# A change to a kernel

A Trainium2 kernel in raw Bass. Each change is traced through the code before it is run; then its result is given, and at the end why.

## The inputs

The reference program's inputs, by name, type and shape:

~~~text
x: float32 [4096, 128]
adj: float32 [4096, 4096]
L0_gnn_W_proj: float32 [128, 128]
L0_gnn_b_proj: float32 [128]
L0_gnn_W_gcn: float32 [128, 128]
L0_gnn_b_gcn: float32 [128]
L0_ffn_Wg: float32 [8, 128]
L0_ffn_bg: float32 [8]
L0_ffn_W1: float32 [8, 512, 128]
L0_ffn_b1: float32 [8, 512]
L0_ffn_W2: float32 [8, 128, 512]
L0_ffn_b2: float32 [8, 128]
~~~

## The kernel

This version passes the check below. Parts that the changes do not touch are left out, as marked.

~~~python
import numpy as np
import concourse.bass as bass
from concourse import mybir
from contextlib import ExitStack
P = 128
IW = 512
CK = 4
WS = 128.0
WX = 16.0
ROW = 130
TS = 256
def gnn_moe_layer(nc, x, adj_tiles, adj_rows, w_proj, b_proj, w_gcn, b_gcn,
                  w_gate, b_gate, w1, b1, w2, b2, out):
    fp32, bf16, fp16, i32 = mybir.dt.float32, mybir.dt.bfloat16, mybir.dt.float16, mybir.dt.int32
    ALU, ACT, AX = mybir.AluOpType, mybir.ActivationFunctionType, mybir.AxisListType
    N, D = x.shape
    C = N // P
    TOPK = 350
    EPS = 1e-5
    E, H = b2.shape[0], w1.shape[2]
    HB = H // P
    NB = N // IW
    NK = C // CK
    NBUF = 4
    R = 4
    SEG = P // R
    STEPS = 15
    SUB = IW // P
    PIECES = [(0, CK), (CK, 3 * CK), (3 * CK, C)]
    XG = 4
    Q = 2 * SUB
    RS = N + TS
    NT = 2 * N // TS + E - 1
    NX = 8
    F0 = 15
    NG = (NT - F0) // NX
    AHEAD = 2
    NTA = NT + AHEAD
    PW = 512
    NPC = E * H // PW
    WAT = [1 + i for i in range(2 * NPC)]
    NCH = NB * NK
    ORDER = list(range(1, NB // 2 + 1)) + [0] + list(range(NB // 2 + 1, NB))
    START = [19, 27, 35, 43, 47, 51, 58, 65]
    AT_ADD, AT_NORM, AT_TURN, AT_COPY, AT_GATE = 1, 2, 3, 3, 4
    AT_CHOOSE, AT_SECOND, AT_EXP, AT_PLACE, AT_PROB, AT_ASSIGN = 4, 5, 5, 6, 6, 6
    LATER = [0] * NB
    OUT = 1
    FIX = NK + OUT + 2
    STEP0 = FIX + 7
    TIE = STEP0 + STEPS
    END = START[-1] + 10
    NOWHERE = 1 << 20
    xs = nc.dram_tensor("routed_rows", (E * RS + TS, ROW), fp32).ap()
    ys = nc.dram_tensor("expert_rows", (2 * N, D), fp32).ap()
    ctx = ExitStack()
    with ctx:
        ctx.enter_context(nc.allow_low_precision(reason="counts of at most 128 are exact"))
        def sb(name, shape, dt=fp32):
            return ctx.enter_context(nc.sbuf_tensor(name, shape, dt))
        def sem(name):
            return ctx.enter_context(nc.semaphore(name))
        xres = sb("xres", [P, C, D])
        g_sb = sb("g_sb", [P, C, D])
        feat_t = sb("feat_t", [P, N])
        w1h, w1l = sb("w1h", [P, E, H], fp16), sb("w1l", [P, E, H], fp16)
        w2h, w2l = sb("w2h", [P, E, HB, D], fp16), sb("w2l", [P, E, HB, D], fp16)
        wstage = sb("wstage", [P, 4, PW])
        abuf = sb("abuf", [P, NBUF, CK, IW])
        tbuf = sb("tbuf", [P, NBUF, CK, IW])
        marks = sb("marks", [P, 2, CK, IW], bf16)
        aug = sb("aug", [P, 2, 2, SUB, ROW])
        xnt = sb("xnt", [P, IW])
        t_flat = tbuf[:, :, :, :].rearrange("p a b c -> p (a b c)")
        xnorm_t = feat_t
        aug_flat = aug[:, :, :, :, :].rearrange("p a b c d -> p (a b c d)")
        h2t = aug_flat[:, 0:2 * IW].rearrange("p (a i) -> p a i", a=2)
        a_flat = abuf[:, :, :, :].rearrange("p a b c -> p (a b c)")
        xld = a_flat[:, 0:NX * 2 * ROW].rearrange("p (n s w) -> p n s w", n=NX, s=2)
        ysb = a_flat[:, 2560:2560 + NX * TS].rearrange("p (n s d) -> p n s d", n=NX, s=2)
        yin = t_flat.rearrange("p (g k c d) -> p g k c d", g=NK, k=2, d=D)
        t_half = t_flat[:, 5632:8192].bitcast(fp16)
        hh = t_half[:, 0:2 * HB * TS].rearrange("p (q h s) -> p q h s", q=2, h=HB)
        hl = t_half[:, 2 * HB * TS:4 * HB * TS].rearrange("p (q h s) -> p q h s", q=2, h=HB)
        xhl = t_half[:, 4 * HB * TS:4 * HB * TS + 4 * TS].rearrange("p (q v s) -> p q v s", q=2, v=2)
        ident = sb("ident", [P, P])
        ident_h = sb("ident_h", [P, P], fp16)
        fold = sb("fold", [P, P])
        nrm = sb("nrm", [P, SUB, D])
        xnorm = [v.rearrange("p (c d) -> p c d", d=D)
                 for v in (nrm[:, :, :].rearrange("p c d -> p (c d)"), xnt[:, :],
                           aug_flat[:, 2 * IW:3 * IW], aug_flat[:, 3 * IW:4 * IW])]
        ones_f = sb("ones_f", [P, P])
        ones_bf = sb("ones_bf", [P, P], bf16)
        before = sb("before", [P, P], bf16)
        same_row = sb("same_row", [P, P], bf16)
        before_row = sb("before_row", [P, P], bf16)
        ones_h = sb("ones_h", [P, P], fp16)
        wp_sb = sb("wp_sb", [P, D])
        wg_sb = sb("wg_sb", [P, D])
# ... lines 101 to 105 left out
        b1_f = sb("b1_f", [E * HB, P])
        b1_h = sb("b1_h", [E * HB, 2, P], fp16)
        b2_f = sb("b2_f", [2, E, D])
        b2_h = sb("b2_h", [2, E, D], fp16)
        b2_hl = sb("b2_hl", [P, E, D], fp16)
        pidx = sb("pidx", [P, 1], i32)
        is_p1 = sb("is_p1", [2, 1])
        is_p0 = sb("is_p0", [2, 1])
        stats = sb("stats", [P, C, 6])
        mean = sb("mean", [P, C])
        var = sb("var", [P, C])
        rstd = sb("rstd", [P, C])
        tmp = sb("tmp", [P, C])
        rowid = sb("rowid", [P, C], i32)
        rowidf = sb("rowidf", [P, C])
# ... lines 121 to 145 left out
        pair = sb("pair", [P, 2], bf16)
        need = sb("need", [P, 1])
        fixrow = sb("fixrow", [P, D])
        fixed = sb("fixed", [P, R])
# ... lines 150 to 180 left out
        bank = [ctx.enter_context(nc.psum_tensor(f"bank{i}", [P, 512], fp32)) for i in range(8)]
# ... lines 182 to 191 left out
        ps_fixt = bank[7][:, 384:384 + P]
        ps_xt = [bank[4 + q][:, 0:TS].bitcast(fp16) for q in range(2)]
        s_x = [sem(f"s_xpiece{i}") for i in range(len(PIECES))]
        s_w = sem("s_w")
# ... lines 196 to 202 left out
        s_b1row = sem("s_b1row")
        s_one = sem("s_one")
        s_const = sem("s_const")
        s_ident = sem("s_ident")
# ... lines 207 to 252 left out
        class RouteSems:
            def __init__(self, v):
                self.r1 = sem("s_r1" + v)
                self.x2 = sem("s_x2" + v)
                self.st = sem("s_st" + v)
                self.ns = sem("s_ns" + v)
                self.xn = sem("s_xn" + v)
                self.r2 = sem("s_r2" + v)
                self.xt = sem("s_xt" + v)
                self.cut = sem("s_cut" + v)
                self.ax = sem("s_ax" + v)
                self.r3 = sem("s_r3" + v)
# ... lines 265 to 270 left out
                self.sl = sem("s_sl" + v)
                self.scat = [sem(f"s_scat{i}" + v) for i in range(2)]
        early, general = RoundSems("_early"), RoundSems("_general")
        routed, rerouted = RouteSems(""), RouteSems("_again")
        fixed_early = sem("s_fixed_early")
        s_padb = sem("s_padb")
        s_padr = sem("s_padr")
# ... lines 278 to 291 left out
        def fetch_rows(eng, f, r):
            eng.wait_ge(f.ids, r + 1)
            eng.sem_inc(s_spare, 1)
            for q in range(R):
                row = eng.value_load(ids[0:1, q:q + 1], min_val=0, max_val=N - 1)
                eng.dma_start(rowval[q * SEG:(q + 1) * SEG, :], adj_rows[bass.ds(row, 1), :]
                              .rearrange("o (s f) -> s (o f)", s=SEG)).then_inc(f.rows, 16)
        def load_experts(nc, eng, t, n):
            return nc.values_load_multi_w_load_instructions(
                tile_ei[0:1, bass.ds(t, n)], engines=[eng.engine], min_val=0, max_val=E - 1,
                skip_runtime_bounds_check_because="tile_ei is min(count, E - 1) of nonnegative counts")[1]
        def read_redo(eng):
            eng.wait_ge(s_redo, 1)
            eng.sem_inc(s_spare, 1)
            return eng.value_load(redo_i[0:1, 0:1], min_val=0, max_val=N)
        def read_rounds(eng):
            eng.wait_ge(s_nr, 1)
            eng.sem_inc(s_spare, 1)
            return eng.value_load(nrounds[0:1, 0:1], min_val=1, max_val=N // R)
        def norm_scale(eng, link, c0, n, fused=True):
            st, mn, vr, rs, tp = (a[:, c0:c0 + n] for a in (stats, mean, var, rstd, tmp))
            eng.tensor_tensor(mn, st[:, :, 1], st[:, :, 4], ALU.add)
            eng.tensor_tensor(vr, st[:, :, 2], st[:, :, 5], ALU.add)
            link(eng.tensor_tensor(tp, st[:, :, 1], st[:, :, 4], ALU.subtract))
            eng.tensor_scalar(mn, mn, 0.5, None, ALU.mult)
            eng.tensor_scalar(vr, vr, 1.0 / D, EPS, ALU.mult, ALU.add)
            if fused:
                link(eng.scalar_tensor_tensor(tp, tp, 0.25, tp, ALU.mult, ALU.mult))
            else:
                link(eng.tensor_tensor(tp, tp, tp, ALU.mult))
                link(eng.tensor_scalar(tp, tp, 0.25, None, ALU.mult))
            link(eng.tensor_tensor(vr, vr, tp, ALU.add))
            link(eng.tensor_scalar(rs.bitcast(i32), vr.bitcast(i32), -0.5, float(0x5F3759DF), ALU.mult, ALU.add))
            link(eng.tensor_scalar(vr, vr, -0.5, None, ALU.mult))
            for step in range(3):
                link(eng.tensor_tensor(tp, rs, rs, ALU.mult))
                link(eng.tensor_tensor(tp, tp, vr, ALU.mult))
                if fused:
                    last = eng.scalar_tensor_tensor(rs, tp, 1.5, rs, ALU.add, ALU.mult)
                else:
                    link(eng.tensor_scalar(tp, tp, 1.5, None, ALU.add))
                    last = eng.tensor_tensor(rs, rs, tp, ALU.mult)
                if step < 2:
                    link(last)
            return last
        block = ctx.enter_context(nc.Block())
        @block.sync
        def _(sp):
            def load_x(i):
                c0, c1 = PIECES[i]
                sp.dma_start(xres[:, c0:c1, :], x[c0 * P:c1 * P, :].rearrange("(c p) d -> p c d", p=P)
                             ).then_inc(s_x[i], 16)
            load_x(0)
            load_x(1)
            for n in range(NCH):
                if n >= NBUF:
                    sp.wait_ge(s_sq, n - NBUF + 1)
                    sp.wait_ge(s_raw, n - NBUF + 1)
                sp.dma_start(abuf[:, n % NBUF, :, :], adj_tiles[n // NK, n % NK, :, :, :]).then_inc(s_a[n % NBUF], 16)
                if n == 0:
                    load_x(2)
            sp.wait_ge(s_padb, 1)
            sp.dma_start(xs[E * RS:E * RS + TS, :].rearrange("(s p) w -> p s w", p=P), pad[:, :, :]
                         ).then_inc(s_pads, 16)
            redo = read_redo(sp)
            with sp.If(redo > 0):
                sp.wait_ge(routed.xn, NB)
                sp.dma_start(xres[:, :, :], x.rearrange("(c p) d -> p c d", p=P)).then_inc(s_xre, 16)
                sp.wait_ge(s_key, 1)
                sp.dma_start(keyrow.rearrange("o (p t) -> o p t", p=P),
# ... lines 362 to 365 left out
                for i in range(2):
                    sp.wait_ge(rerouted.scat[i], NB // 2 * Q * 16)
            sp.wait_ge(s_padr, 1)
            for e in range(E):
                row = sp.value_load(pad_i[0:1, e:e + 1], min_val=0, max_val=E * RS - TS)
                sp.dma_start(xs[bass.ds(row, TS), :].rearrange("(p s) w -> p s w", p=P), pad[:, :, :]
                             ).then_inc(s_pads, 16)
            sp.wait_ge(s_pads, 16 * (E + 1))
            for i in range(2):
                sp.wait_ge(routed.scat[i], NB // 2 * Q * 16)
            sp.wait_ge(s_tab, 1)
            def load_tile(t, u):
                row = sp.value_load(tile_ri[0:1, bass.ds(t, 1)], min_val=0, max_val=E * RS)
                sp.dma_start(xld[:, u, :, :], xs[bass.ds(row, TS), :].rearrange("(p s) w -> p s w", p=P)
                             ).then_inc(s_xl[u], 16)
            for t in range(F0):
# ... lines 382 to 405 left out
        def _(pool):
            links = [0]
            def link(ins):
                links[0] += 1
                ins.then_inc(s_pool, 1)
                pool.wait_ge(s_pool, links[0])
# ... lines 412 to 420 left out
            def load_weights(i):
                if i >= 4:
                    pool.wait_ge(s_split, i - 3)
                pool.dma_start(wstage[:, i % 4, :], w_in[1 - i // NPC][:, i % NPC * PW:(i % NPC + 1) * PW]
                               ).then_inc(s_wst[i % 4], 16)
# ... lines 426 to 434 left out
            link(pool.affine_select(out=fold[:, :], in_=fold[:, :], compare_op=ALU.not_equal, fill=0.0,
                                    base=-2 * (P - 1), pattern=[[1, P]], channel_multiplier=1))
            pool.tensor_copy(ident_h[:, :], ident[:, :]).then_inc(s_one, 1)
            link(pool.memset(ones_h[:, :], WX))
            link(pool.affine_select(out=before[:, :], in_=ones_bf[:, :], compare_op=ALU.is_ge, fill=0.0, base=-1,
# ... lines 440 to 476 left out
            link(pool.tensor_copy(b2_h[:, :, :], b2_f[:, :, :]))
            link(pool.tensor_tensor(b2_f[:, :, :], b2_f[:, :, :], b2_h[:, :, :], ALU.subtract))
            link(pool.tensor_scalar(b2_f[:, :, :], b2_f[:, :, :], is_p1[:, 0:1], 0.0, ALU.mult, ALU.add))
            link(pool.memset(b2_hl[:, :, :], 0.0))
            link(pool.tensor_scalar(b2_hl[0:2, :, :], b2_h[:, :, :], is_p0[:, 0:1], 0.0, ALU.mult, ALU.add))
            pool.tensor_tensor(b2_hl[0:2, :, :], b2_hl[0:2, :, :], b2_f[:, :, :], ALU.add).then_inc(s_const, 1)
            def unit_column():
                pool.wait_ge(s_gp, NK)
                row = aug[:, :, :, :, 0:D].bitcast(fp16)
                pool.memset(row[:, :, :, :, 2 * D - 1:2 * D], 0.0)
                pool.memset(row[:, :, :, :, D - 1:D], 1.0).then_inc(s_one, 1)
            def bias_row():
                pool.wait_ge(s_b1, 2)
                pool.wait_ge(s_split, 2 * NPC)
                for v, dst in enumerate((w1h, w1l)):
                    pool.dma_start(dst[P - 1:P, :, :].rearrange("o e (b p) -> o (e b) p", p=P),
                                   b1_h[:, v, :].rearrange("r (o p) -> r o p", o=1)).then_inc(s_b1row, 16)
            def scatter(i, rs):
                pool.wait_ge(rs.sl, i + 1)
                pool.wait_ge(rs.meta, i + 1)
                pool.wait_ge(rs.ax, i + 1)
                for k in range(2):
                    for cc in range(SUB):
                        pool.indirect_dma_start(
                            xs, bass.IndirectOffsetOnAxis(ap=slots[:, i % 2, k * SUB + cc:k * SUB + cc + 1], axis=0),
                            aug[:, i % 2, k, cc, :], None).then_inc(rs.scat[i % 2], 16)
            unit_column()
            for i in range(8, 2 * NPC):
                load_weights(i)
            bias_row()
            for i, b in enumerate(ORDER):
                if i:
                    scatter(i - 1, routed)
            scatter(NB - 1, routed)
            redo = read_redo(pool)
            with pool.If(redo > 0):
                for b in range(NB):
                    scatter(b, rerouted)
            def store_tile(t, u, loop=True):
                pool.wait_ge(s_yo, t + 1)
                if loop:
                    pool.sem_inc(s_spare, 1)
                for s in range(2):
                    pool.indirect_dma_start(
                        ys, bass.IndirectOffsetOnAxis(ap=xld[:, u, s, D:D + 1].bitcast(i32), axis=0),
                        ysb[:, u, s, :], None, bounds_check=2 * N - 1, oob_is_err=False).then_inc(s_sc[u], 16)
            for t in range(F0):
                store_tile(t, t % NX, loop=False)
            with pool.Fori(0, NG) as g:
                for j in range(NX):
                    store_tile(g * NX + F0 + j, (F0 + j) % NX)
        @block.vector
        def _(dve):
            chain = [s_dve, 0]
            def link(ins):
                chain[1] += 1
                ins.then_inc(chain[0], 1)
                dve.wait_ge(chain[0], chain[1])
            def normal_group(g):
                if g >= XG:
                    dve.wait_ge(s_tr, g - XG + 1)
                for c in range(g * CK, (g + 1) * CK):
                    ins = dve.tensor_scalar(xnorm[g % XG][:, c % CK, :], xres[:, c, :], mean[:, c:c + 1],
                                            rstd[:, c:c + 1], ALU.subtract, ALU.mult)
                ins.then_inc(s_xn1, 1)
            for i, (c0, c1) in enumerate(PIECES):
                dve.wait_ge(s_x[i], 16)
                for c in range(c0, c1):
                    last = dve.bn_stats(stats[:, c, :], xres[:, c, :])
                link(last)
                link(norm_scale(dve, link, c0, c1 - c0))
                for g in range(c0 // CK, c1 // CK):
                    normal_group(g)
            CHAIN = 2 + 3 * STEPS + 1 + 4 + R
            TOTS = STEPS + 1
            links = [0]
            def rlink(f, r, ins):
                links[0] += 1
                ins.then_inc(f.chain, 1)
                dve.wait_ge(f.chain, r * CHAIN + links[0])
            def pick_rows(f, r, row):
                links[0] = 0
                rlink(f, r, dve.max(top[:, :], row))
                dve.tensor_scalar(ids[:, :], top[:, :], -1.0, 0.0, ALU.add, ALU.max).then_inc(f.ids, 1)
                dve.scalar_tensor_tensor(row, row, top[:, R - 1:R], row, ALU.is_lt, ALU.mult)
                rlink(f, r, dve.memset(thr[:, :], 0.0))
            def square_rows(f, r):
                dve.wait_ge(f.rows, (r + 1) * 16 * R)
                dve.scalar_tensor_tensor(rowval[:, :], rowval[:, :], 0.0, rowval[:, :], ALU.max, ALU.mult
                                         ).then_inc(f.rsq, 1)
            def count_candidates(f, r, b):
                rlink(f, r, dve.tensor_tensor(cand[:, :], bits[:, b, :], thr[:, :].bitcast(i32).to_broadcast([P, 4]),
                                              ALU.bitwise_or))
                if b == 0:
                    dve.wait_ge(f.val, r + 1)
                for k in range(1, 4):
                    last = dve.tensor_scalar(rowbf[:, k, :], rowval[:, :], cand[:, k:k + 1].bitcast(fp32), None,
                                             ALU.is_ge, ALU.add, accum_out=ncand[:, k:k + 1])
                last.then_inc(f.part, 1)
            def raise_threshold(f, r, b):
                dve.wait_ge(f.tot, r * TOTS + b + 1)
                rlink(f, r, dve.scalar_tensor_tensor(okc[:, :], ps_ncand, float(TOPK), cand[:, :].bitcast(fp32),
                                                     ALU.is_ge, ALU.mult))
                rlink(f, r, dve.tensor_reduce(thr[:, :], okc[:, :], AX.X, ALU.max))
            def count_ties(f, r):
                dve.tensor_scalar(rowgt[:, :], rowval[:, :], thr[:, 0:1], None, ALU.is_gt, ALU.add,
                                  accum_out=pair[:, 0:1])
                dve.tensor_scalar(roweq[:, :], rowval[:, :], thr[:, 0:1], None, ALU.is_equal, ALU.add,
                                  accum_out=pair[:, 1:2]).then_inc(f.part, 1)
                dve.wait_ge(f.part, (r + 1) * TOTS)
                rlink(f, r, dve.tensor_tensor_scan(rowsc[:, :], ones_f[:, :], roweq[:, :], 0.0, ALU.mult, ALU.add))
            def mask_rows(f, r):
                dve.wait_ge(f.tot, (r + 1) * TOTS)
                rlink(f, r, dve.tensor_scalar(need[:, :], ps_tie[:, 0:1], -1.0, float(TOPK), ALU.mult, ALU.add))
                rlink(f, r, dve.tensor_tensor(need[:, :], need[:, :], ps_tie[:, 1:2], ALU.subtract))
                rlink(f, r, dve.scalar_tensor_tensor(roweq[:, :], rowsc[:, :], need[:, 0:1], roweq[:, :],
                                                     ALU.is_le, ALU.mult))
                rlink(f, r, dve.tensor_tensor(rowgt[:, :], rowgt[:, :], roweq[:, :], ALU.add))
                dve.tensor_tensor(rowgt[:, :], rowgt[:, :], rowval[:, :], ALU.mult).then_inc(f.keep, 1)
            def rows_turned(f, r):
                dve.wait_ge(f.rt, r + 1)
                dve.tensor_copy(row_t[:, :], ps_rowt).then_inc(f.rtc, 1)
            def write_features(f, r):
                dve.wait_ge(f.fix, r + 1)
                dve.sem_inc(s_spare, 1)
                rows = [dve.value_load(ids[0:1, q:q + 1], min_val=0, max_val=N - 1) for q in range(R)]
                for q in range(R):
                    rlink(f, r, dve.tensor_copy(feat_t[:, bass.ds(rows[q], 1)], fixed[:, q:q + 1]))
                assert links[0] == CHAIN, links
            def spread(v):
                return v[:, :].rearrange("p (c o) -> p c o", o=1).to_broadcast([P, SUB, E])
            def first_of_max(src, m, onehot):
                link(dve.tensor_reduce(m[:, :], src, AX.X, ALU.max))
                link(dve.tensor_tensor(hit[:, :, :], src, spread(m), ALU.is_equal))
                link(dve.tensor_tensor(hit[:, :, :], hit[:, :, :], eidx[:, :, :], ALU.mult))
                link(dve.tensor_reduce(pick[:, :], hit[:, :, :], AX.X, ALU.max))
                return dve.tensor_tensor(onehot, eidx[:, :, :], spread(pick), ALU.is_equal)
            def add_features(i, b, rs, scale=False):
                dve.wait_ge(rs.r1, i + 1)
                xb = xres[:, b * SUB:(b + 1) * SUB, :]
                dve.tensor_tensor(xb, xb, ps_x2[:, :].rearrange("p (c d) -> p c d", c=SUB), ALU.add
                                  ).then_inc(rs.x2, 1)
                dve.wait_ge(rs.x2, i + 1)
                for cc in range(SUB):
                    last = dve.bn_stats(stats[:, b * SUB + cc, :], xres[:, b * SUB + cc, :])
                if scale:
                    link(last)
                    last = norm_scale(dve, link, b * SUB, SUB)
                last.then_inc(rs.ns if scale else rs.st, 1)
            def normalise(i, b, rs):
                dve.wait_ge(rs.ns, i + 1)
                if i:
                    dve.wait_ge(rs.r2, i)
                    dve.wait_ge(rs.cut, 2 * i)
                for cc in range(SUB):
                    c = b * SUB + cc
                    last = dve.tensor_scalar(nrm[:, cc, :], xres[:, c, :], mean[:, c:c + 1],
                                             rstd[:, c:c + 1], ALU.subtract, ALU.mult)
                last.then_inc(rs.xn, 1)
            def cut_rows(i, rs):
                q = i % 2
                if i >= 2:
                    dve.wait_ge(rs.scat[q], i // 2 * Q * 16)
                if i == 0:
                    dve.wait_ge(s_one, 2)
                dve.wait_ge(rs.xn, i + 1)
                row = aug[:, q, 0, :, 0:D].bitcast(fp16)
                dve.tensor_copy(row[:, :, 0:D - 1], nrm[:, :, 0:D - 1]).then_inc(rs.cut, 1)
                dve.wait_ge(rs.cut, 2 * i + 1)
                dve.tensor_tensor(row[:, :, D:2 * D - 1], nrm[:, :, 0:D - 1], row[:, :, 0:D - 1], ALU.subtract
                                  ).then_inc(rs.cut, 1)
            def choose(i, b, rs):
                dve.wait_ge(rs.r3, i + 1)
                dve.tensor_tensor(scores[:, :, :], ps_gate.rearrange("p (c e) -> p c e", e=E),
                                  gate_b[:, :].rearrange("p (o e) -> p o e", o=1).to_broadcast([P, SUB, E]), ALU.add
                                  ).then_inc(rs.score, 1)
                dve.wait_ge(rs.score, i + 1)
                if i:
                    dve.wait_ge(rs.r4, i)
                link(first_of_max(scores[:, :, :], m1, oh[:, 0:SUB, :]))
                link(dve.scalar_tensor_tensor(masked[:, :, :], oh[:, 0:SUB, :], -3.0e38, scores[:, :, :],
                                              ALU.mult, ALU.add))
            def choose_second(i, b, rs):
                first_of_max(masked[:, :, :], m2, oh[:, SUB:Q, :]).then_inc(rs.oh, 1)
                dve.tensor_tensor(ex[:, :], m2[:, :], m1[:, :], ALU.subtract).then_inc(rs.df, 1)
            def probabilities(i, b, rs):
                q = i % 2
                for k in range(2):
                    dve.tensor_copy(aug[:, q, k, :, D].bitcast(i32), dest[:, k, b * SUB:(b + 1) * SUB])
                dve.wait_ge(rs.ex, i + 1)
                link(dve.tensor_scalar(p1[:, :], ex[:, :], 1.0, None, ALU.add))
                link(dve.reciprocal(p1[:, :], p1[:, :]))
                link(dve.tensor_scalar(p1[:, :], p1[:, :], 1.0 / (WS * WX), None, ALU.mult))
                dve.tensor_copy(aug[:, q, 0, :, D + 1], p1[:, :])
                dve.tensor_tensor(aug[:, q, 1, :, D + 1], ex[:, :], p1[:, :], ALU.mult).then_inc(rs.meta, 1)
            def assign(i, rs):
                q = i % 2
                dve.wait_ge(rs.r4, i + 1)
                link(dve.tensor_tensor(place[:, :, :], ps_place,
                                       base[:, :].rearrange("p (o e) -> p o e", o=1).to_broadcast([P, Q, E]), ALU.add))
                link(dve.tensor_tensor(place[:, :, :], place[:, :, :], oh[:, :, :], ALU.mult))
                if i >= 2:
                    dve.wait_ge(rs.scat[q], i // 2 * Q * 16)
                dve.tensor_reduce(slots[:, q, :], place[:, :, :], AX.X, ALU.add)
                dve.tensor_tensor(base[:, :], base[:, :], ps_total, ALU.add).then_inc(rs.sl, 1)
                dve.wait_ge(rs.sl, i + 1)
            def counts_out(ib):
                dve.wait_ge(s_pc, ib + 1)
                dve.tensor_copy(count[:, ib * SUB:(ib + 1) * SUB], ps_cnt[ib % 2][:, 0:SUB]).then_inc(s_cnt, 1)
            def mark_positive(n):
                ib, k = n // NK, n % NK
                mark, bits_in = marks[:, ib % 2, :, :], abuf[:, n % NBUF, :, :].bitcast(i32)
# ... lines 689 to 701 left out
            def split_piece(i):
                j = i % NPC
                if i < NPC:
# ... lines 705 to 708 left out
                    dve.wait_ge(s_whi, i + 1)
                    dve.scalar_tensor_tensor(lo, src, WS, hi, ALU.mult, ALU.subtract).then_inc(s_split, 1)
                else:
                    dve.wait_ge(s_fold, j + 1)
                    dve.tensor_copy(w1h[:, j, :], bank[4 + j % 2][:, :]).then_inc(s_whi, 1)
                    dve.wait_ge(s_whi, i + 1)
                    dve.tensor_tensor(w1l[:, j, :], bank[4 + j % 2][:, :], w1h[:, j, :], ALU.subtract
                                      ).then_inc(s_split, 1)
            def split_bias():
                dve.wait_ge(s_b1t, 1)
                link(dve.tensor_scalar(b1_f[:, :], bank[7][0:E * HB, 0:P], WX, None, ALU.mult))
                dve.tensor_copy(b1_h[:, 0, :], b1_f[:, :]).then_inc(s_b1, 1)
                dve.wait_ge(s_b1, 1)
                dve.tensor_tensor(b1_h[:, 1, :], b1_f[:, :], b1_h[:, 0, :], ALU.subtract).then_inc(s_b1, 1)
            for n in range(END):
                if n < NCH:
# ... lines 725 to 730 left out
                if n >= NK and n % NK == OUT + 1:
                    if n // NK <= NB:
                        counts_out(n // NK - 1)
                if n == FIX:
                    dve.wait_ge(s_const, 1)
                    dve.wait_ge(s_cnt, 1)
                    link(dve.tensor_scalar(key0[:, :], count[:, 0:SUB], float(TOPK), None, ALU.is_gt))
                    link(dve.scalar_tensor_tensor(key0[:, :], count[:, 0:SUB], 0.0, key0[:, :], ALU.is_lt, ALU.add))
                    dve.tensor_tensor(key0[:, :], key0[:, :], rowidf[:, 0:SUB], ALU.mult).then_inc(s_key0, 1)
                if n == FIX + 2:
                    dve.wait_ge(s_keyrow0, 16)
                    pick_rows(early, 0, keyrow0[:, :])
                if n == FIX + 5:
                    square_rows(early, 0)
                if STEP0 < n <= TIE:
                    raise_threshold(early, 0, n - STEP0 - 1)
                if STEP0 <= n < TIE:
                    count_candidates(early, 0, n - STEP0)
                if n == TIE:
                    count_ties(early, 0)
                if n == TIE + 1:
                    mask_rows(early, 0)
                if n == TIE + 2:
                    rows_turned(early, 0)
                if n == TIE + 7:
                    write_features(early, 0)
                    dve.memset(tmp[:, :], 0.0).then_inc(fixed_early, 1)
                for i, b in enumerate(ORDER):
                    if n == START[i] + AT_ADD:
                        add_features(i, b, routed, scale=True)
                    if n == START[i] + LATER[i] + AT_NORM:
                        normalise(i, b, routed)
                        cut_rows(i, routed)
                    if n == START[i] + LATER[i] + AT_CHOOSE:
                        choose(i, b, routed)
                    if n == START[i] + LATER[i] + AT_SECOND:
                        choose_second(i, b, routed)
                    if n == START[i] + LATER[i] + AT_PROB:
                        probabilities(i, b, routed)
                    if n == START[i] + LATER[i] + AT_ASSIGN:
                        assign(i, routed)
            dve.wait_ge(s_cnt, NB)
            link(dve.tensor_scalar(flags[:, :], count[:, :], float(TOPK), None, ALU.is_gt))
            link(dve.scalar_tensor_tensor(flags[:, :], count[:, :], 0.0, flags[:, :], ALU.is_lt, ALU.add))
            dve.tensor_reduce(flagged[:, 0:1], flags[:, :], AX.X, ALU.add)
            dve.tensor_reduce(flagged[:, 1:2], flags[:, 0:SUB], AX.X, ALU.add).then_inc(s_flagged, 1)
            dve.wait_ge(s_nflags, 1)
            link(dve.tensor_copy(nflags[:, :], ps_flag[0:1, :]))
            link(dve.tensor_scalar(nflags[:, 1:2], nflags[:, 1:2], float(R), None, ALU.min))
            dve.tensor_tensor(redo_i[:, :], nflags[:, 0:1], nflags[:, 1:2], ALU.subtract).then_inc(s_redo, 1)
            redo = read_redo(dve)
            with dve.If(redo > 0):
                chain[:], before_if = [s_dve2, 0], chain[:]
                for i in range(2):
                    dve.wait_ge(routed.scat[i], NB // 2 * Q * 16)
                link(dve.tensor_copy(base[:, :], base_i[:, :]))
                dve.tensor_tensor(key[:, :], flags[:, :], rowidf[:, :], ALU.mult).then_inc(s_key, 1)
                dve.wait_ge(s_keyrow, 16)
                link(dve.tensor_scalar(keyflag, keyrow, 0.0, None, ALU.is_gt))
                link(dve.tensor_reduce(nflag[:, :], keyflag, AX.X, ALU.add))
                link(dve.tensor_scalar(nflag[:, :], nflag[:, :], 1.0 / R, 0.5 - 0.5 / R, ALU.mult, ALU.add))
                dve.tensor_scalar(nrounds[:, :], nflag[:, :], 1.0, None, ALU.max).then_inc(s_nr, 1)
                rounds = read_rounds(dve)
                with dve.Fori(0, rounds) as r:
                    pick_rows(general, r, keyrow)
                    square_rows(general, r)
                    for b in range(STEPS):
                        count_candidates(general, r, b)
                        raise_threshold(general, r, b)
                    count_ties(general, r)
                    mask_rows(general, r)
                    rows_turned(general, r)
                    write_features(general, r)
                dve.memset(tmp[:, :], 0.0).then_inc(s_fixed, 1)
                dve.wait_ge(s_fixed, 1)
                dve.wait_ge(s_xre, 16)
                for b in range(NB):
                    add_features(b, b, rerouted, scale=True)
                    normalise(b, b, rerouted)
                    cut_rows(b, rerouted)
                    choose(b, b, rerouted)
                    choose_second(b, b, rerouted)
                    probabilities(b, b, rerouted)
                    assign(b, rerouted)
                chain[:] = before_if
            dve.tensor_copy(pad_i[:, :], base[0:1, :]).then_inc(s_padr, 1)
            first = dve.tensor_tensor(tiles[:, :], base[0:1, :], base_i[0:1, :], ALU.subtract)
            link(first)
            link(dve.tensor_scalar(tiles_i[:, :], tiles[:, :], 1.0 / TS, 0.5 - 0.5 / TS, ALU.mult, ALU.add))
            link(dve.tensor_copy(tiles[:, :], tiles_i[:, :]))
            link(dve.tensor_tensor_scan(ends[:, :], ones_f[0:1, 0:E], tiles[:, :], 0.0, ALU.mult, ALU.add))
            link(dve.tensor_scalar(skip[:, :], tiles[:, :], -float(TS), float(RS), ALU.mult, ALU.add))
            TT = [1, NTA, E]
            link(dve.tensor_tensor(past, tnum[:, :, :],
                                   ends[:, :].rearrange("p (o e) -> p o e", o=1).to_broadcast(TT), ALU.is_ge))
            link(dve.tensor_reduce(tile_e[:, :], past, AX.X, ALU.add))
            link(dve.tensor_tensor(jump, past,
                                   skip[:, :].rearrange("p (o e) -> p o e", o=1).to_broadcast(TT), ALU.mult))
            link(dve.tensor_reduce(tile_r[:, :], jump, AX.X, ALU.add))
            link(dve.scalar_tensor_tensor(tile_r[:, :], tnum[:, :, 0], float(TS), tile_r[:, :], ALU.mult, ALU.add))
            dve.tensor_scalar(tile_ei[:, :], tile_e[:, :], float(E - 1), None, ALU.min)
            dve.tensor_scalar(tile_ri[:, :], tile_r[:, :], float(E * RS), None, ALU.min).then_inc(s_tab, 1)
            def copy_x(t, q, fresh=False):
                dve.wait_ge(s_xp, t + 1)
                if not fresh:
                    dve.wait_ge(s_h, (t - 1) * 2)
                dve.tensor_copy(xhl[:, q, :, :].rearrange("p v s -> p (v s)"), ps_xt[q]).then_inc(s_xc, 1)
            def cut_h(t, q):
                for half in range(2):
                    hb = slice(half * 2, half * 2 + 2)
                    dve.wait_ge(s_relu, t * 2 + half + 1)
                    dve.scalar_tensor_tensor(hl[:, q, hb, :].rearrange("p h s -> p (h s)"), bank[2 * q + half][:, :],
                                             0.0, hh[:, q, hb, :].rearrange("p h s -> p (h s)"),
                                             ALU.max, ALU.subtract).then_inc(s_hs, 1)
            copy_x(0, 0, fresh=True)
            copy_x(1, 1, fresh=True)
            for t in range(F0):
                cut_h(t, t % 2)
# ... lines 849 to 853 left out
            for g in range(NK):
                xb = xres[:, g * CK:(g + 1) * CK, :]
                dve.wait_ge(s_yl[g], 16)
                link(dve.tensor_tensor(xb, xb, yin[:, g, 0, :, :], ALU.add))
                dve.tensor_tensor(xb, xb, yin[:, g, 1, :, :], ALU.add).then_inc(s_sum, 1)
        @block.scalar
        def _(act):
# ... lines 861 to 866 left out
            def square_chunk(n):
                act.wait_ge(s_a[n % NBUF], (n // NBUF + 1) * 16)
                if n >= NBUF:
                    act.wait_ge(s_pe, n - NBUF + 1)
                act.activation(tbuf[:, n % NBUF, :, :], abuf[:, n % NBUF, :, :], ACT.Square).then_inc(s_sq, 1)
            def tanh_chunk(n):
                act.wait_ge(s_sq, n + 1)
                act.activation(tbuf[:, n % NBUF, :, :], tbuf[:, n % NBUF, :, :], ACT.Tanh).then_inc(s_t, 1)
            def turned_out(g):
                act.wait_ge(s_tr, g + 1)
                act.activation(xnorm_t[:, g * IW:(g + 1) * IW], [ps_x2, ps_xn][g % 2][:, :], ACT.Copy
                               ).then_inc(s_trc, 1)
            def projected_out(g):
                act.wait_ge(s_proj, g + 1)
                if g >= 2:
                    act.wait_ge(s_gp, g - 1)
                act.activation(h2t[:, g % 2, :], bank[6 + g % 2][:, :], ACT.Tanh, bias=bp_sb[:, 0:1]).then_inc(s_h2, 1)
            def gcn_out(g):
                act.wait_ge(s_gp, g + 1)
                act.activation(g_sb[:, g * CK:(g + 1) * CK, :],
                               ps_feat[1][:, :].rearrange("p (c d) -> p c d", c=CK), ACT.Copy).then_inc(s_g, 1)
# ... lines 888 to 894 left out
            def tanh_rows(f, r):
                act.wait_ge(f.rsq, r + 1)
                act.activation(rowval[:, :], rowval[:, :], ACT.Tanh).then_inc(f.val, 1)
            def features_out(f, r):
                act.wait_ge(f.fmm, r + 1)
                act.activation(fixrow[0:R, :], ps_fixrow, ACT.Copy).then_inc(f.frow, 1)
            def relu_rows(f, r):
                act.wait_ge(f.ft, r + 1)
                act.activation(fixed[:, :], ps_fixt[:, 0:R], ACT.Relu, bias=bg_sb[:, 0:1]).then_inc(f.fix, 1)
            def copy_norm(i, rs):
                q = i % 2
                act.wait_ge(rs.r2, i + 1)
                if i:
                    act.wait_ge(rs.r3, i)
                act.activation(xnt[:, :], ps_xn[:, :], ACT.Copy).then_inc(rs.xt, 1)
                act.wait_ge(rs.cut, 2 * i + 2)
                act.activation(aug[:, q, 1, :, 0:D], aug[:, q, 0, :, 0:D], ACT.Copy).then_inc(rs.ax, 1)
            def exp_diff(i, rs):
                act.wait_ge(rs.df, i + 1)
                act.activation(ex[:, :], ex[:, :], ACT.Exp).then_inc(rs.ex, 1)
            def feat_out(ib):
                act.wait_ge(s_pe, (ib + 1) * NK)
                act.activation(feat_t[:, ib * IW:(ib + 1) * IW], ps_feat[ib % 2][:, :], ACT.Relu,
                               bias=bg_sb[:, 0:1]).then_inc(s_ev, 1)
            for n in range(END):
# ... lines 920 to 931 left out
                if n >= NK and n % NK == (OUT if n < NCH else 0):
                    if n // NK <= NB:
                        feat_out(n // NK - 1)
                if n == FIX:
# ... lines 936 to 944 left out
                if n == TIE + 6:
                    relu_rows(early, 0)
                for i in range(NB):
                    if n == START[i] + LATER[i] + AT_COPY:
                        copy_norm(i, routed)
                    if n == START[i] + LATER[i] + AT_EXP:
                        exp_diff(i, routed)
            redo = read_redo(act)
            with act.If(redo > 0):
                rounds = read_rounds(act)
                with act.Fori(0, rounds) as r:
                    tanh_rows(general, r)
                    features_out(general, r)
                    relu_rows(general, r)
                for b in range(NB):
                    copy_norm(b, rerouted)
                    exp_diff(b, rerouted)
            def relu_h(t, q, fresh=False):
                if not fresh:
                    act.wait_ge(s_y, t - 1)
                for half in range(2):
                    act.wait_ge(s_h, t * 2 + half + 1)
                    act.activation(hh[:, q, half * 2:half * 2 + 2, :].rearrange("p h s -> p (h s)"),
                                   bank[2 * q + half][:, :], ACT.Relu).then_inc(s_relu, 1)
            def y_out(t, u, q):
                act.wait_ge(s_y, t + 1)
                for s in range(2):
                    last = act.activation(ysb[:, u, s, :], bank[6 + q][:, s * D:(s + 1) * D], ACT.Copy,
                                          scale=xld[:, u, s, D + 1:D + 2])
                last.then_inc(s_yo, 1)
            for t in range(F0):
# ... lines 976 to 984 left out
            for g in range(NK):
                act.wait_ge(s_sum, g + 1)
                act.dma_start(out[g * IW:(g + 1) * IW, :].rearrange("(c p) d -> p c d", p=P),
                              xres[:, g * CK:(g + 1) * CK, :]).then_inc(s_out, 16)
        @block.tensor
        def _(pe):
            def transposes(src, dst, done):
                for cc in range(CK):
                    last = pe.transpose(dst[:, cc * P:(cc + 1) * P], src(cc), ident[:, :])
                last.then_inc(done, 1)
            pe.wait_ge(s_ident, 1)
            def turn_group(g):
                pe.wait_ge(s_xn1, g + 1)
                if g >= 2:
                    pe.wait_ge(s_trc, g - 1)
                transposes(lambda cc: xnorm[g % XG][:, cc, :], [ps_x2, ps_xn][g % 2], s_tr)
            def project(g):
                pe.wait_ge(s_trc, g + 1)
                if g >= 2:
                    pe.wait_ge(s_h2, g - 1)
                pe.matmul(bank[6 + g % 2][:, :], wp_sb[:, :], xnorm_t[:, g * IW:(g + 1) * IW],
                          start=True, stop=True).then_inc(s_proj, 1)
            def gcn(g):
                pe.wait_ge(s_h2, g + 1)
                if g:
                    pe.wait_ge(s_g, g)
                for cc in range(CK):
                    last = pe.matmul(ps_feat[1][:, cc * P:(cc + 1) * P], h2t[:, g % 2, cc * P:(cc + 1) * P],
                                     wg_sb[:, :], start=True, stop=True)
                last.then_inc(s_gp, 1)
# ... lines 1015 to 1019 left out
            TOTS = STEPS + 1
            def total_candidates(f, r, b):
                pe.wait_ge(f.part, r * TOTS + b + 1)
                pe.matmul(ps_ncand, same_row[:, :], ncand[:, :], start=True, stop=True).then_inc(f.tot, 1)
            def total_ties(f, r):
                pe.wait_ge(f.part, (r + 1) * TOTS)
                pe.matmul(ps_tie[:, 0:1], same_row[:, :], pair[:, 0:1], start=True, stop=True)
                pe.matmul(ps_tie[:, 1:2], before_row[:, :], pair[:, 1:2], start=True, stop=True
                          ).then_inc(f.tot, 1)
            def turn_rows(f, r):
                pe.wait_ge(f.keep, r + 1)
                pe.transpose(ps_rowt, rowgt[:, :], ident[:, :]).then_inc(f.rt, 1)
            def row_features(f, r, cs=range(C)):
                pe.wait_ge(f.rtc, r + 1)
                for c in cs:
                    last = pe.matmul(ps_fixrow, row_t[:, c::SEG], g_sb[:, c, :], start=(c == 0), stop=(c == C - 1))
                if cs[-1] == C - 1:
                    last.then_inc(f.fmm, 1)
            def turn_features(f, r):
                pe.wait_ge(f.frow, r + 1)
                pe.transpose(ps_fixt, fixrow[:, :], ident[:, :]).then_inc(f.ft, 1)
            def features_back(i, b, rs):
                if i:
                    pe.wait_ge(rs.x2, i)
                transposes(lambda cc: feat_t[:, (b * SUB + cc) * P:(b * SUB + cc + 1) * P], ps_x2, rs.r1)
            def normal_transpose(i, rs):
                pe.wait_ge(rs.xn, i + 1)
                if i:
                    pe.wait_ge(rs.xt, i)
                transposes(lambda cc: nrm[:, cc, :], ps_xn, rs.r2)
            def gate(i, rs):
                pe.wait_ge(rs.xt, i + 1)
                if i:
                    pe.wait_ge(rs.sl, i)
                for cc in range(SUB):
                    dst = ps_gate[:, cc * E:(cc + 1) * E]
                    last = pe.matmul(dst, xnt[:, cc * P:(cc + 1) * P], gate_w[:, :], start=True, stop=True)
                last.then_inc(rs.r3, 1)
            def places(i, rs):
                pe.wait_ge(rs.oh, i + 1)
                pe.matmul(ps_place, before[:, :], oh[:, :, :], start=True, stop=False, skip_group_check=True)
                for j in range(Q - 1):
                    n = Q - 1 - j
                    pe.matmul(ps_place[:, j + 1:, :], ones_bf[:, :],
                              oh[:, j:j + 1, :].to_broadcast([P, n, E]), start=False, stop=(j == Q - 2),
                              skip_group_check=True)
                for j in range(Q):
                    last = pe.matmul(ps_total, ones_bf[:, :], oh[:, j, :], start=(j == 0), stop=(j == Q - 1))
                last.then_inc(rs.r4, 1)
            def chunk_features(n):
                ib, k, buf = n // NK, n % NK, n % NBUF
                if k == 0 and ib >= 2:
                    pe.wait_ge(s_ev, ib - 1)
                if ib == 0:
                    pe.wait_ge(s_g, k + 1)
                pe.wait_ge(s_t, n + 1)
                for cc in range(CK):
                    c = k * CK + cc
                    last = pe.matmul(ps_feat[ib % 2][:, :], g_sb[:, c, :], tbuf[:, buf, cc, :],
                                     start=(c == 0), stop=(c == C - 1))
                last.then_inc(s_pe, 1)
            def block_counts(ib):
                if ib >= 2:
                    pe.wait_ge(s_cnt, ib - 1)
                if ib == 0:
                    pe.wait_ge(s_const, 1)
                pe.wait_ge(s_ind, 2 * ib + 2)
                for s in range(SUB):
                    last = pe.matmul(ps_cnt[ib % 2][:, s:s + 1], marks[:, ib % 2, 0, s * P:(s + 1) * P],
                                     ones_bf[:, 0:1], start=True, stop=True)
                last.then_inc(s_pc, 1)
            for n in range(END):
# ... lines 1092 to 1106 left out
                for i, b in enumerate(ORDER):
                    if n == START[i]:
# ... lines 1109 to 1111 left out
                        if b == 0:
                            pe.wait_ge(fixed_early, 1)
                        features_back(i, b, routed)
                    if n == START[i] + LATER[i] + AT_TURN:
# ... lines 1116 to 1134 left out
                for j in range(NPC):
                    i = NPC + j
                    if n == WAT[i] - 1:
                        if j == 0:
                            pe.wait_ge(s_one, 1)
                            pe.wait_ge(s_trc, NK)
                        pe.wait_ge(s_wst[i % 4], (i // 4 + 1) * 16)
# ... lines 1142 to 1145 left out
            pe.wait_ge(s_flagged, 1)
            pe.matmul(ps_flag, ones_bf[:, :], flagged[:, :], start=True, stop=True).then_inc(s_nflags, 1)
            redo = read_redo(pe)
            with pe.If(redo > 0):
# ... lines 1150 to 1165 left out
            pe.wait_ge(s_tab, 1)
            def turn_x(t, u, q, fresh=False):
                if not fresh:
                    pe.wait_ge(s_xc, t - 1)
                for v in range(2):
                    for s in range(2):
                        last = pe.transpose(ps_xt[q][:, (v * 2 + s) * P:(v * 2 + s + 1) * P],
                                            xld[:, u, s, 0:D].bitcast(fp16)[:, v * D:(v + 1) * D], ident_h[:, :])
                last.then_inc(s_xp, 1)
            def layer1(t, q, e, fresh=False):
                pe.wait_ge(s_xc, t + 1)
                for hb in range(HB):
# ... lines 1178 to 1185 left out
                    if hb % 2:
                        last.then_inc(s_h, 1)
            def layer2(t, q, e, fresh=False):
                if not fresh:
                    pe.wait_ge(s_yo, t - 1)
# ... lines 1191 to 1227 left out
def kernel(**inputs):
# ... lines 1229 to 1232 left out
    N = adj.shape[0]
    C = N // P
    w1, w2, b1 = a["L0_ffn_W1"], a["L0_ffn_W2"], a["L0_ffn_b1"]
    E, H, D = w1.shape
# ... lines 1237 to 1250 left out
    for name, v in laid.items():
        v = np.ascontiguousarray(v)
        arrays["in_" + name] = v
        args.append(nc.dram_tensor("in_" + name, v.shape, mybir.dt.from_np(v.dtype), kind="ExternalInput").ap())
    res = nc.dram_tensor("out_0", a["x"].shape, mybir.dt.float32, kind="ExternalOutput").ap()
# ... lines 1256 to 1259 left out
~~~

## The check

Each version is built for the chip and then run in the instruction-level simulator with its race detector on. The run must end, and the outputs must be finite and agree with the reference within bounds. A version can fail by a data race, a semaphore race, a deadlock, NaN or inf, wrong values, a read of memory that it has not written, or a refusal by the build. The simulator fills memory that was never written with NaN and refuses most reads of bytes that still belong to an earlier tile.

## Change 1, to the kernel above

~~~diff
--- before.py
+++ after.py
@@ -42,9 +42,10 @@
     NCH = NB * NK
     ORDER = list(range(1, NB // 2 + 1)) + [0] + list(range(NB // 2 + 1, NB))
     START = [19, 27, 35, 43, 47, 51, 58, 65]
+    POOLED = 4
     AT_ADD, AT_NORM, AT_TURN, AT_COPY, AT_GATE = 1, 2, 3, 3, 4
     AT_CHOOSE, AT_SECOND, AT_EXP, AT_PLACE, AT_PROB, AT_ASSIGN = 4, 5, 5, 6, 6, 6
-    LATER = [0] * NB
+    LATER = [2] * POOLED + [0] * (NB - POOLED)
     OUT = 1
     FIX = NK + OUT + 2
     STEP0 = FIX + 7
@@ -334,6 +335,28 @@
                 if step < 2:
                     link(last)
             return last
+        def normalise(eng, i, b, rs):
+            eng.wait_ge(rs.ns, i + 1)
+            if i:
+                eng.wait_ge(rs.r2, i)
+                eng.wait_ge(rs.cut, 2 * i)
+            for cc in range(SUB):
+                c = b * SUB + cc
+                last = eng.tensor_scalar(nrm[:, cc, :], xres[:, c, :], mean[:, c:c + 1],
+                                         rstd[:, c:c + 1], ALU.subtract, ALU.mult)
+            last.then_inc(rs.xn, 1)
+        def cut_rows(eng, i, rs):
+            q = i % 2
+            if i >= 2:
+                eng.wait_ge(rs.scat[q], i // 2 * Q * 16)
+            if i == 0:
+                eng.wait_ge(s_one, 2)
+            eng.wait_ge(rs.xn, i + 1)
+            row = aug[:, q, 0, :, 0:D].bitcast(fp16)
+            eng.tensor_copy(row[:, :, 0:D - 1], nrm[:, :, 0:D - 1]).then_inc(rs.cut, 1)
+            eng.wait_ge(rs.cut, 2 * i + 1)
+            eng.tensor_tensor(row[:, :, D:2 * D - 1], nrm[:, :, 0:D - 1], row[:, :, 0:D - 1], ALU.subtract
+                              ).then_inc(rs.cut, 1)
         block = ctx.enter_context(nc.Block())
         @block.sync
         def _(sp):
@@ -500,11 +523,18 @@
                         pool.indirect_dma_start(
                             xs, bass.IndirectOffsetOnAxis(ap=slots[:, i % 2, k * SUB + cc:k * SUB + cc + 1], axis=0),
                             aug[:, i % 2, k, cc, :], None).then_inc(rs.scat[i % 2], 16)
+            def scale(i, b, rs):
+                pool.wait_ge(rs.st, i + 1)
+                norm_scale(pool, link, b * SUB, SUB, fused=False).then_inc(rs.ns, 1)
             unit_column()
             for i in range(8, 2 * NPC):
                 load_weights(i)
             bias_row()
             for i, b in enumerate(ORDER):
+                if i < POOLED:
+                    scale(i, b, routed)
+                    normalise(pool, i, b, routed)
+                    cut_rows(pool, i, routed)
                 if i:
                     scatter(i - 1, routed)
             scatter(NB - 1, routed)
@@ -623,28 +653,6 @@
                     link(last)
                     last = norm_scale(dve, link, b * SUB, SUB)
                 last.then_inc(rs.ns if scale else rs.st, 1)
-            def normalise(i, b, rs):
-                dve.wait_ge(rs.ns, i + 1)
-                if i:
-                    dve.wait_ge(rs.r2, i)
-                    dve.wait_ge(rs.cut, 2 * i)
-                for cc in range(SUB):
-                    c = b * SUB + cc
-                    last = dve.tensor_scalar(nrm[:, cc, :], xres[:, c, :], mean[:, c:c + 1],
-                                             rstd[:, c:c + 1], ALU.subtract, ALU.mult)
-                last.then_inc(rs.xn, 1)
-            def cut_rows(i, rs):
-                q = i % 2
-                if i >= 2:
-                    dve.wait_ge(rs.scat[q], i // 2 * Q * 16)
-                if i == 0:
-                    dve.wait_ge(s_one, 2)
-                dve.wait_ge(rs.xn, i + 1)
-                row = aug[:, q, 0, :, 0:D].bitcast(fp16)
-                dve.tensor_copy(row[:, :, 0:D - 1], nrm[:, :, 0:D - 1]).then_inc(rs.cut, 1)
-                dve.wait_ge(rs.cut, 2 * i + 1)
-                dve.tensor_tensor(row[:, :, D:2 * D - 1], nrm[:, :, 0:D - 1], row[:, :, 0:D - 1], ALU.subtract
-                                  ).then_inc(rs.cut, 1)
             def choose(i, b, rs):
                 dve.wait_ge(rs.r3, i + 1)
                 dve.tensor_tensor(scores[:, :, :], ps_gate.rearrange("p (c e) -> p c e", e=E),
@@ -754,13 +762,14 @@
                     rows_turned(early, 0)
                 if n == TIE + 7:
                     write_features(early, 0)
-                    dve.memset(tmp[:, :], 0.0).then_inc(fixed_early, 1)
+                    dve.memset(need[:, :], 0.0).then_inc(fixed_early, 1)
                 for i, b in enumerate(ORDER):
                     if n == START[i] + AT_ADD:
-                        add_features(i, b, routed, scale=True)
+                        add_features(i, b, routed, scale=(i >= POOLED))
                     if n == START[i] + LATER[i] + AT_NORM:
-                        normalise(i, b, routed)
-                        cut_rows(i, routed)
+                        if i >= POOLED:
+                            normalise(dve, i, b, routed)
+                            cut_rows(dve, i, routed)
                     if n == START[i] + LATER[i] + AT_CHOOSE:
                         choose(i, b, routed)
                     if n == START[i] + LATER[i] + AT_SECOND:
@@ -806,8 +815,8 @@
                 dve.wait_ge(s_xre, 16)
                 for b in range(NB):
                     add_features(b, b, rerouted, scale=True)
-                    normalise(b, b, rerouted)
-                    cut_rows(b, rerouted)
+                    normalise(dve, b, b, rerouted)
+                    cut_rows(dve, b, rerouted)
                     choose(b, b, rerouted)
                     choose_second(b, b, rerouted)
                     probabilities(b, b, rerouted)
~~~

### Trace

1. The hunks in order.
   - `POOLED = 4` is new, and `LATER` becomes `[2,2,2,2,0,0,0,0]` (eight blocks by `START`).
   - `normalise` and `cut_rows` move to kernel scope with an `eng` argument. They touch `nrm`, `aug`, `rs.xn` and `rs.cut`.
   - The Pool queue gains `scale`, which waits `rs.st`, runs `norm_scale(..., fused=False)` and increments `rs.ns`. For i = 0..3 it then runs `normalise` and `cut_rows` before `scatter(i - 1)`.
   - The vector copies of the two helpers go.
   - The early memset writes `need` instead of `tmp`.
   - `add_features` gets `scale=(i >= POOLED)`, so it increments `rs.st` for i < 4 and `rs.ns` after.
   - The rerouted calls pass `dve`.

2. Names and operands. `rs.st` exists in `RouteSems`. On Pool, `norm_scale` uses tensor_tensor and tensor_scalar on `stats`, `mean`, `var`, `rstd` and `tmp`, all in SBUF. `normalise` reads `xres` and writes `nrm`, and `cut_rows` writes `aug`, also SBUF. No PSUM operand reaches GpSimd, which the Trainium skill's PSUM page forbids. The `fused=False` branch avoids scalar_tensor_tensor.

3. The memset. `tmp` is now written by Pool for blocks 0..3, so a vector memset over all of `tmp` at TIE + 7 could collide. With NK = 8, taking N = 4096, FIX is 11, STEP0 18, TIE 33, and the memset falls at n = 40. `need` was last used by the vector queue itself in `mask_rows` at n = 34, with linked reads. That closes it.

4. Pool order and deadlock. At i = 0, `scale` waits `st >= 1`, given at n = 20. `normalise` waits `ns >= 1`, and `cut_rows` waits `s_one >= 2`, both increments being Pool's own and earlier. At i = 1, `normalise` waits `r2 >= 1` and `cut >= 2`; then `scatter(0)` waits `sl`, `meta`, `ax` at 1, given around n = 27. At i = 2, `cut_rows` waits `scat[0] >= 128`, which the eight DMAs of `scatter(0)` supply. At i = 3, `scat[1] >= 128` comes from `scatter(1)`, issued in trip 2. No cycle shows there.

5. The return to vector at i = 4. `normalise(dve, 4)` at n = 49 waits `r2 >= 4` and `cut >= 8`. `cut` reaches 8 after Pool's `cut_rows(3)`. `choose(3)` stands before it at n = 49 and needs `gate(3)`, PE n = 49. `cut_rows(dve, 4)` waits `scat[0] >= 256`, from `scatter(2)`, whose `sl` and `meta` come at n = 43. All producers are earlier, so there is no deadlock.

6. Is the slot of `aug` still protected for other writers? The vector `cut_rows` waited `scat[q]` before `probabilities` on the same queue; that wait has moved to Pool. `probabilities(2)` at n = 43 first copies `dest` into `aug[:, 0, k, :, D]`, before its wait on `rs.ex`. `choose(2)` gives `r3 >= 3`, hence `xt >= 3`, hence `xn >= 3`; Pool's `normalise(2)` sits before the `scat[0] >= 128` wait, so that chain does not prove `scatter(0)` has finished reading. `assign(2)` waits `scat[0]`, but later.

7. Another path exists. ACT's `copy_norm(2)` at n = 40 waits `cut >= 6`, which follows the scatter wait, and later tanh chunks on ACT gate `chunk_features` on PE through `s_t`. Whether PE passes such a chunk before `gate(2)` at n = 41 or before `block_counts(4)`, awaited at n = 42, depends on left-out loop lines. This remains open. For i = 3, `probabilities(3)` at n = 51 follows the vector wait `cut >= 8` at n = 49, hence `scat[1] >= 128`, so it is ordered.

8. The other shared buffers. `nrm` goes from Pool to PE through `xn`, and is rewritten after `r2 >= i` and `cut >= 2 * i`. The ACT copy of `aug` waits `cut >= 2 * i + 2`. `mean` and `rstd` columns are separate per block, and `st` orders Pool after the vector queue's initial pass.

9. Semaphores that now have two incrementing engines: `xn`, `cut` and `ns`. For `xn` and `cut`, the vector increments for i = 4 come after `r2 >= 4` and `cut >= 8`, so after all of Pool's. What of `ns`? Pool gives increments 1..4. `add_features(4, scale=True)` gives one more from the vector queue at n = 48, through `last.then_inc(rs.ns if scale else rs.st, 1)`.

10. Following that one. Pool's `normalise(3)` waits `ns >= 4`, after `scale(3)`, which waits `st >= 4` from n = 44. The vector queue then reaches n = 48, where `add_features(4)` waits only `r1 >= 5` and `x2 >= 5`. `features_back(4)`, PE n = 47, waits `x2 >= 4`. PE's `normal_transpose(3)`, which needs `xn >= 4`, is at n = 48, after `features_back(4)`. ACT's `copy_norm(3)` is at n = 48, and `choose(3)` on the vector queue is at n = 49.

11. Thus no printed wait before the vector increment depends on `scale(3)` finishing. `ns` can be 3 from Pool plus 1 from vector when Pool tests `ns >= 4`, so `normalise(3)` may pass before `rstd` of its own block is finished. The GPSIMD page of the Trainium skill says completion is what gates a semaphore waiter, and here a foreign increment can stand in for it. Usual timing hides this: the vector queue is four chunk steps behind. An ordering check does not rely on timing.

12. The rerouted path uses only the vector queue for `ns`, `xn` and `cut`, so it stays single-producer.

13. Weighing. No deadlock, illegal operand or unwritten read was found. The column D write at i = 2 is only possibly unordered, because unseen loop lines may order it. The wait on `routed.ns` at 4, reachable by increments of two unordered engines, follows from printed lines. The forecast is a semaphore race on `rs.ns`. The main doubt is whether the detector reports a case that usual timing keeps in order.

Verdict before the run: it fails with a semaphore race (chance of passing: 40 in 100).

### Result

The version failed with a data race.

~~~text
RaceCondition: Single-core race (core 0)
WRITE(aug) without proper synchronization with prior op READ(aug) that updates s_scat0 to 16, but this WRITE only waited on s_scat0 >= 0. The prior op is SDMA packets on SWDGE queue 0 (qPoolDynamic) engines 0,1,2,3,4,5,6,7,8,9,10,11,12,13,14,15 (#23 on engine 0).
Prior Instruction I-1193 :  PL DMACopy out=[dt.float32@routed_rows_set:[[130, 35072], [1, 130]]] in=[dt.float32@aug_set:[[2080, 128], [1, 130]], dt.int32@slots_set:[[16, 128], [1, 1]], R[Pool_last_index_1191]] queue=qPoolDynamic mode=Copy oob_is_err=True cce_op=AluOpType.bypass single_packet=False ant_dge_precooked=False  update:S[s_scat0]+=16
Current Instruction I-2718 : DVE TensorCopy out=[dt.int32@aug_set+128:[[2080, 128], [130, 4]]] in=[dt.int32@dest_set+12:[[64, 128], [1, 4]]] 
~~~

## Trying a fix

Step 6 found it: I-2718 copies `dest_set+12`, so b = 3 and i = 2, into `aug_set+128`, while I-1193 may still read. `probabilities` needs its own `rs.scat[q]` wait. Steps 9 to 11's `ns` overlap also needs ordering: vector must await Pool's increments.

~~~diff
--- before.py
+++ after.py
@@ -652,4 +652,6 @@
                 if scale:
                     link(last)
+                    if i:
+                        dve.wait_ge(rs.ns, i)
                     last = norm_scale(dve, link, b * SUB, SUB)
                 last.then_inc(rs.ns if scale else rs.st, 1)
@@ -670,4 +672,6 @@
             def probabilities(i, b, rs):
                 q = i % 2
+                if i >= 2:
+                    dve.wait_ge(rs.scat[q], i // 2 * Q * 16)
                 for k in range(2):
                     dve.tensor_copy(aug[:, q, k, :, D].bitcast(i32), dest[:, k, b * SUB:(b + 1) * SUB])
~~~

At i = 2 the vector queue now waits for 128 on `scat[0]`, all eight DMAs of `scatter(0)`, before touching column D. `add_features(4)` increments `ns` only after Pool's four. Neither wait forms a cycle: `scatter(0)` needs only block 0's results, and `scale(3)` needs `st >= 4`, given at n = 44. The remaining risk is an ordering in left-out loop lines that this early stop hid. Chance of passing: 85 in 100.

The patched version passed the check.

The run confirms that the check accepts both waits together; neither was tested alone, and the patched version was not run on a chip. The patch cures the `aug` fault and keeps the work on Pool. It orders a little more than it must: `norm_scale` for i = 4 now starts after Pool's `scale(3)`, though only its last increment needed that. "`scatter(0)` needs only block 0's results": `ORDER[0]` is 1, so trip 0 needs block 1's. On Pool's queue `scatter(0)` also stands behind `scale(1)`, `normalise(1)` and `cut_rows(1)`, which need block 2's `st`, given at n = 28. That is still before the new wait at n = 43, so there is no cycle.

## Why change 1 failed

The deciding rule is on the Trainium skill's DMA page: the full completion count shows that a DMA is done with its bytes, a partial count does not, and here the WRITE had only waited on `s_scat0 >= 0`. Before the change, `cut_rows` stood ahead of `probabilities` on the vector queue, and its `rs.scat[q]` wait covered both. On a chip a late `scatter(0)` could send block 3's destination ids with block 1's rows (not run).

The trace in hindsight. Step 6 reached the exact pair of accesses. Step 7 then left it open on a supposed path through tanh chunks, and step 13 ranked it below `rs.ns` as "only possibly unordered". `gate(2)` itself waits only on `xt >= 3`, which `copy_norm(2)` gives before its `cut >= 6` wait, and on `sl >= 2`, which the vector queue's own `assign(1)` gives. The loop lines that place the chunks are not printed, so step 7 could not rule its path out; the message does. Step 13 also ignored order: the copy falls at n = 43, the `ns` increment at n = 48. A slip without effect: the "blocks 0..3" of step 3 are trips i = 0..3, which `ORDER` makes blocks 1 to 4.

The `ns` fault of steps 9 to 11 holds by the printed lines, though no run shows it. In the patched version `dve.wait_ge(rs.ns, i)` puts the vector increment after the four that Pool's `ns >= 4` counts. An increment ordered after the counted ones cannot stand in for any of them, so it need not also follow Pool's wait.

To carry over. When a helper holding a wait moves to another engine, check each later access left on the old queue that the wait also ordered. A semaphore the new engine raises before that wait does not carry it.
